# A change to a kernel

A Trainium2 kernel in raw Bass. Each change is traced through the code before it is run; then its result is given, and at the end why.

## The inputs

From the reference program:

~~~python
kernel_name = 'mk_lm_tower_d2_tok_ids1024_r4_85170c'
~~~

The reference program's inputs, by name, type and shape:

~~~text
x: int32 [8, 1024]
L0_tok_embed_table: float32 [64, 256]
L0_tok_conv_w: float32 [256, 256, 4]
L0_tok_conv_b: float32 [256]
L0_tok_norm_w: float32 [256]
L0_attn_conv_w: float32 [512, 256, 3]
L0_attn_conv_b: float32 [512]
L0_attn_in_w: float32 [512, 512]
L0_attn_in_b: float32 [512]
L0_attn_A_log: float32 [512, 16]
L0_attn_Dskip: float32 [512]
L0_attn_dt_w: float32 [512, 512]
L0_attn_dt_b: float32 [512]
L0_attn_Bp_w: float32 [16, 512]
L0_attn_Bp_b: float32 [16]
L0_attn_Cp_w: float32 [16, 512]
L0_attn_Cp_b: float32 [16]
L0_attn_out_w: float32 [256, 512]
L0_attn_out_b: float32 [256]
L0_ffn_gate_W: float32 [256, 4]
L0_ffn_gate_b: float32 [4]
L0_ffn_W1: float32 [4, 256, 256]
L0_ffn_b1: float32 [4, 256]
L0_ffn_g1: float32 [4, 256]
L0_ffn_be1: float32 [4, 256]
L0_ffn_W2: float32 [4, 256, 256]
L0_ffn_b2: float32 [4, 256]
L0_ffn_g2: float32 [4, 256]
L0_ffn_be2: float32 [4, 256]
L1_attn_W_qkv: float32 [256, 768]
L1_attn_W_o: float32 [256, 256]
L1_ffn_tile_sigs: float32 [8, 32]
L1_ffn_W: float32 [8, 256, 256]
L1_ffn_b: float32 [8, 256]
~~~

## The kernel

This version passes the check below. Parts that the changes do not touch are left out, as marked.

~~~python
from contextlib import ExitStack
import numpy as np
import concourse.bass as bass
from concourse import mybir
ALU = mybir.AluOpType
ACT = mybir.ActivationFunctionType
F32 = mybir.dt.float32
BF16 = mybir.dt.bfloat16
I32 = mybir.dt.int32
AX_X = mybir.AxisListType.X
P = 128
B = 8
S = 1024
D = 256
NT = S // P
DC = D // P
HALF = 512
NH = S // HALF
VOCAB = 64
TAPS = 4
E = 512
EC = E // P
NS = 16
K3 = 3
NE = 4
HEADS = 16
DH = 16
QUADS = HEADS // 4
TILES = 8
PDIM = 32
RMS_EPS = 1.1920929e-07
LN_EPS = 1e-05
MASKED = -1e30
class Signal:
    def __init__(self, sem, per_batch, start):
        self.sem, self.per_batch, self.start = sem, per_batch, start
    def at(self, b, n):
        return b * self.per_batch + (n + self.start)
class Chain:
    def __init__(self, eng, signal, base):
        self.eng, self.sem, self.base, self.n = eng, signal.sem, base, 0
    def step(self, ins):
        self.n += 1
        ins.then_inc(self.sem, 1)
    def settle(self):
        self.eng.wait_ge(self.sem, self.base + self.n)
MAX_GROUPS = [(i, c * HALF, min((i + 1) * P - c * HALF, HALF), (i * P) // HALF == c)
              for i in range(NT) for c in range(NH) if c * HALF < (i + 1) * P]
PROB_GROUPS = [(i, max(half * HALF, i * P), (half + 1) * HALF - max(half * HALF, i * P), i * P >= half * HALF)
               for half in range(NH) for i in range(NT) if i * P < (half + 1) * HALF]
def by_heads(groups, banks):
    units = []
    for group in groups:
        size = banks * (2 if group[2] <= HALF // 2 else 1)
        units += [(*group, tuple(range(j, j + size))) for j in range(0, 4, size)]
    return units
MAX_UNITS = by_heads(MAX_GROUPS, 1)
PROB_UNITS = by_heads(PROB_GROUPS, 2)
RAW = len(MAX_UNITS)
UNITS = len(PROB_UNITS)
HALF_UNITS = sum(t0 < HALF for i, t0, cols, diag, heads in PROB_UNITS)
SLOTS = 2
LAG = SLOTS
PROBS = 3
EARLY = 8
STACKS = 3
Q_PARTS = (0, 0, 1, 1, 0, 2)
K_PARTS = (0, 1, 0, 1, 2, 0)
STACK = DH * len(Q_PARTS)
SHIFT = 3
BIAS_ROWS = 96
PASS = 2 * NS
STEPS = NE * NT // 2
# ... lines 74 to 90 left out
FIRST = [("raw", 0, k) for k in range(RAW)] + [("rows", 0, 0)] + [("raw", 1, k) for k in range(EARLY)]
PLANS = [turn_plan(g) for g in range(QUADS)]
LAST = [("y", QUADS - 1, 1)]
SIDE = {unit: k for k, unit in enumerate(FIRST + [u for plan in PLANS for side in plan for u in side] + LAST)}
assert len(SIDE) == QUADS * (RAW + 1 + NH)
def side_bank(at):
    return 4 + at % 4 if at < RAW else at % 2
def build(nc, a, out):
    with ExitStack() as ctx:
        def sb(name, shape, dt=F32):
            return ctx.enter_context(nc.sbuf_tensor(name, shape, dt))
        def signal(name, per_batch=0, start=0):
            return Signal(ctx.enter_context(nc.semaphore(name)), per_batch, start)
        ident = sb("ident", [P, P])
# ... lines 105 to 141 left out
        xn = sb("xn", [P, NT, D])
        xT = sb("xT", [P, DC, S + 2])
        stats = sb("stats", [P, NT, 6])
        mv = sb("mv", [P, NT, 2])
        deviation = sb("deviation", [P, NT])
        rstd = sb("rstd", [P, NT])
# ... lines 148 to 155 left out
        gate = sb("gate", [P, NT, NE])
# ... lines 157 to 195 left out
        delta = buf_delta[:, :].rearrange("p (c s) -> p c s", c=EC)
        du = buf_du[:, :].rearrange("p (c s) -> p c s", c=EC)
        y = buf_y[:, :].rearrange("p (c s) -> p c s", c=EC)
        decay = buf_decay[:, :].rearrange("p (c s) -> p c s", c=EC)
        scan = buf_scan[:, :].rearrange("p (c s) -> p c s", c=4)
        drive = buf_u[:, 0:2 * S].rearrange("p (c s) -> p c s", c=2)
        c_rows = buf_u[:, 2 * S:4 * S].rearrange("p (c s) -> p c s", c=2)
# ... lines 203 to 224 left out
        qk_dram = nc.dram_tensor("qk_parts", (4, SHIFT, P, S), BF16, kind="Internal").ap()
        ps = ctx.enter_context(nc.psum_tensor("ps", [P, 8, HALF], F32))
        def heads_view(bank, cols, heads):
            if len(heads) == 2:
                return ps[:, bank:bank + 2, 0:cols]
            return ps[:, bank:bank + 2, :].rearrange("p r (h s) -> p (r h) s", h=2)[:, :, 0:cols]
        def raw_view(bank, cols, heads):
            return ps[:, bank, 0:len(heads) * (HALF // len(heads))]\
                .rearrange("p (h s) -> p h s", h=len(heads))[:, :, 0:cols]
        def probs_view(slot, cols, heads):
            if len(heads) == 2:
                return probs[:, slot, :, 0:cols]
            return probs[:, slot, :, :].rearrange("p r (h s) -> p (r h) s", h=2)[:, :, 0:cols]
        def tile_bank(i):
            return ps[:, i // 2, (i % 2) * D:(i % 2 + 1) * D]
        def span(i):
            return slice(1 + i * P, 1 + (i + 1) * P)
# ... lines 242 to 251 left out
        onehot_done = signal("onehot_done", 2)
# ... lines 253 to 258 left out
        ln_stats = signal("ln_stats", 4 * NT // 2)
        ln_dev = signal("ln_dev", 4 * NT // 2)
        ln_rstd = signal("ln_rstd", 4 * NT // 2)
        ln_norm = signal("ln_norm", 4 * NT)
# ... lines 263 to 269 left out
        sp_exp = signal("sp_exp", EC)
        sp_ln = signal("sp_ln", EC)
        delta_ready = signal("delta_ready", EC)
        du_ready = signal("du_ready", EC)
        y_init = signal("y_init", EC)
        bc_mm = signal("bc_mm", 1)
        bc_split = signal("bc_split", 1)
        b_rows_mm = signal("b_rows_mm", 2 * NS)
        c_rows_mm = signal("c_rows_mm", 2 * NS)
        c_rows_out = signal("c_rows_out", 2 * NS, start=1)
        decay_ready = signal("decay_ready", NS * EC, start=1)
        drive_ready = signal("drive_ready", NS * EC, start=1)
        scan_ready = signal("scan_ready", NS * EC, start=4)
        read_out = signal("read_out", NS * EC, start=4)
        y_added = signal("y_added", NS * EC, start=4)
        y_out = signal("y_out", EC)
        mix_mm = signal("mix_mm", NT // 2)
        gate_mm = signal("gate_mm", 1)
        gate_shift = signal("gate_shift", 1)
        gate_exp = signal("gate_exp", 1)
# ... lines 290 to 308 left out
        out_added = signal("out_added", STEPS)
# ... lines 310 to 334 left out
        routed = signal("routed", TILES, start=2)
# ... lines 336 to 349 left out
        ALL_IN = 16 * len(loads)
        def alone(eng):
            eng.sem_inc(passed.sem, 1)
# ... lines 353 to 360 left out
            def place_quad(b, g):
                for r, which in enumerate((Q_PARTS, K_PARTS)):
                    for m, t in enumerate(which):
                        src = qk_dram[2 * (g // 2) + r, t].rearrange("(q j d) s -> q d j s", q=2, j=4)[g % 2]
                        sp.dma_start(stack[g % STACKS][r][DH * m:DH * (m + 1), :, :], src).then_inc(placed[g].sem, 16)
            def place_rows(b, g):
                sp.wait_ge(side_read.sem, side_read.at(b, SIDE["rows", g, 0] + 1))
                for j in range(4):
                    sp.dma_start(stack[g % STACKS][0][STACK:STACK + SHIFT, j, :],
                                 max_rows[SHIFT * j:SHIFT * (j + 1), g % 2, :]).then_inc(rows_placed[g].sem, 16)
            def load_ids(b):
                for j in range(TAPS):
                    late = TAPS - 1 - j
                    half = slice((j % 2) * VOCAB, (j % 2 + 1) * VOCAB)
                    sp.dma_start(ids[half, j // 2, late:S],
                                 a["x"][b, 0:S - late].partition_broadcast(VOCAB)).then_inc(ids_in.sem, 16)
# ... lines 377 to 418 left out
        def _(pool):
# ... lines 420 to 430 left out
            pool.wait_ge(prep_dve.sem, PREP_DVE)
            pool.memset(ids[:, :, 0:TAPS - 1], -1).then_inc(ids_clear.sem, 1)
            with pool.Fori(0, B) as b:
                for q in range(2):
                    with pool.Fori(0, NS // 2) as m:
                        for k in range(2):
                            for j in range(2):
                                pool.wait_ge(c_rows_out.sem, c_rows_out.at(b, q * NS + k + 1) + m * 2)
                                pool.wait_ge(scan_ready.sem, scan_ready.at(b, PASS * q + 2 * k + j + 1) + m * 4)
                                nc.gpsimd.tensor_tensor(scan[:, 2 * k + j, :], scan[:, 2 * k + j, :], c_rows[:, k, :],
                                                        ALU.mult).then_inc(read_out.sem, 1)
                pool.wait_ge(mix_mm.sem, mix_mm.at(b, NT // 2))
                alone(pool)
# ... lines 444 to 481 left out
        def _(act):
# ... lines 483 to 489 left out
            def copy_turned(b, k, p):
                act.wait_ge(ln_turned.sem, ln_turned.at(b, k * 4 + p + 1))
                nc.scalar.activation(xT[:, :, 1 + 2 * P * p:1 + 2 * P * (p + 1)],
                                     ps[:, 6 + p % 2, :].rearrange("p (c s) -> p c s", c=DC),
                                     ACT.Copy).then_inc(xT_ready.sem, 1)
            def root(dst, src, scale, eps, done):
                nc.scalar.activation(dst, src, ACT.Sqrt, bias=eps[:, 0:1], scale=scale).then_inc(done.sem, 1)
            def norm_root(b, norm, p):
                tiles = slice(2 * p, 2 * p + 2)
                act.wait_ge(ln_stats.sem, ln_stats.at(b, norm * NT // 2 + p + 1))
                root(deviation[:, tiles], mv[:, tiles, 1], 1.0, ln_eps, ln_dev)
            def norm_and_turn(b, norm, k):
                for kind, p in (("root", 0), ("root", 1), ("root", 2), ("copy", 0), ("root", 3), ("copy", 1),
                                ("copy", 2), ("copy", 3)):
                    if kind == "root":
                        norm_root(b, norm, p)
                    else:
                        copy_turned(b, k, p)
            act.wait_ge(prep_dve.sem, PREP_DVE)
            with act.Fori(0, B) as b:
# ... lines 510 to 543 left out
                                             bias=1.0).then_inc(sp_ln.sem, 1)
                act.wait_ge(bc_split.sem, bc_split.at(b, 1))
                act.wait_ge(delta_ready.sem, delta_ready.at(b, EC))
                act.wait_ge(du_ready.sem, du_ready.at(b, EC))
                act.wait_ge(y_init.sem, y_init.at(b, EC))
                alone(act)
                def state_pair(q, m):
                    for k in range(2):
                        states = m * 2 + k
                        act.wait_ge(c_rows_mm.sem, c_rows_mm.at(b, q * NS + k + 1) + m * 2)
                        act.wait_ge(read_out.sem, read_out.at(b, PASS * q + 2 * k - 2) + m * 4)
                        nc.scalar.activation(c_rows[:, k, :], ps[:, 2:4, :].rearrange("p r s -> p (r s)"),
                                             ACT.Copy).then_inc(c_rows_out.sem, 1)
                        for j in range(2):
                            act.wait_ge(scan_ready.sem, scan_ready.at(b, PASS * q + 2 * k + j - 3) + m * 4)
                            alone(act)
                            c = 2 * q + j
                            nc.scalar.activation(decay[:, 2 * k + j, :], delta[:, c, :], ACT.Exp,
                                                 scale=neg_a[:, states, c:c + 1]).then_inc(decay_ready.sem, 1)
                def y_to_sbuf(q):
                    for j in range(2):
                        act.wait_ge(y_added.sem, y_added.at(b, PASS * (q + 1) - 1 + j))
                        nc.scalar.activation(y[:, 2 * q + j, :], ps[:, 4 + 2 * j:6 + 2 * j, :].rearrange("p r s -> p (r s)"),
                                             ACT.Copy).then_inc(y_out.sem, 1)
                for q in range(2):
                    state_pair(q, 0)
                    if q == 1:
                        y_to_sbuf(0)
                    with act.Fori(1, NS // 2) as m:
                        state_pair(q, m)
                y_to_sbuf(1)
                norm_and_turn(b, 1, 1)
                for k in range(STEPS + 2):
                    if k < STEPS:
                        act.wait_ge(hid_stats.sem, hid_stats.at(b, k + 1))
                        root(exp_dev[:, 0, k % 2, :], exp_mv[:, 0, k % 2, :, 1], 1.0, ln_eps, hid_dev)
                    if k == 0:
                        act.wait_ge(gate_shift.sem, gate_shift.at(b, 1))
                        nc.scalar.activation(gate[:, :, :], gate[:, :, :], ACT.Exp).then_inc(gate_exp.sem, 1)
                    if k >= 2:
                        s = k - 2
                        act.wait_ge(out_stats.sem, out_stats.at(b, s + 1))
# ... lines 586 to 594 left out
                            last = nc.scalar.activation(hid_T[:, s % 2, c, :], ps[:, 6 + s % 2, c * 2 * P:(c + 1) * 2 * P],
                                                        ACT.Relu, bias=be1[:, e, c:c + 1], scale=g1[:, e, c:c + 1])
                        last.then_inc(hid_ready.sem, 1)
                    if k == 2:
                        act.wait_ge(gate_turned.sem, gate_turned.at(b, 1))
                        nc.scalar.activation(gate_T, ps[0:NE, 4:6, :].rearrange("p r s -> p (r s)"),
                                             ACT.Copy).then_inc(gate_T_ready.sem, 1)
                norm_and_turn(b, 2, 2)
                for n in range(4):
                    act.wait_ge(qk_sum.sem, qk_sum.at(b, n + 1))
                    if n >= 2:
# ... lines 606 to 632 left out
        def _(pe):
# ... lines 634 to 670 left out
            def turn(b, k, norm):
                for p in range(NT // 2):
                    if norm is not None:
                        pe.wait_ge(ln_norm.sem, ln_norm.at(b, norm * NT + 2 * p + 2))
                    if p >= 2:
                        pe.wait_ge(xT_ready.sem, xT_ready.at(b, k * 4 + p - 1))
                    for c in range(DC):
                        for r in range(2):
                            last = nc.tensor.transpose(ps[:, 6 + p % 2, (2 * c + r) * P:(2 * c + r + 1) * P],
                                                       xn[:, 2 * p + r, c * P:(c + 1) * P], ident[:, :])
                    last.then_inc(ln_turned.sem, 1)
            with pe.Fori(0, B) as b:
                pe.wait_ge(onehot_done.sem, onehot_done.at(b, 2))
                for i in range(NT):
                    if i >= 2:
                        pe.wait_ge(tok_rot.sem, tok_rot.at(b, i - 1))
# ... lines 687 to 724 left out
                def state_rows(q, m, k):
                    states = m * 2 + k
                    pe.wait_ge(drive_ready.sem, drive_ready.at(b, PASS * q + 2 * k) + m * 4)
                    for half in range(NH):
                        last = mm(ps[:, half, :], pick_state[:, states, :],
                                  bc_parts[:, half * HALF:(half + 1) * HALF], start=True, stop=True)
                    last.then_inc(b_rows_mm.sem, 1)
                    pe.wait_ge(c_rows_out.sem, c_rows_out.at(b, q * NS + k) + m * 2)
                    for half in range(NH):
                        last = mm(ps[:, 2 + half, :], pick_state[:, states + NS, :],
                                  bc_parts[:, half * HALF:(half + 1) * HALF], start=True, stop=True)
                    last.then_inc(c_rows_mm.sem, 1)
                def add_shares(q, m, k, stop=False):
                    for j in range(2):
                        pe.wait_ge(read_out.sem, read_out.at(b, PASS * q + 2 * k + j + 1) + m * 4)
                        alone(pe)
                        for half in range(NH):
                            last = mm(ps[:, 4 + 2 * j + half, :], ident[:, :],
                                      scan[:, 2 * k + j, half * HALF:(half + 1) * HALF], start=False, stop=stop)
                        last.then_inc(y_added.sem, 1)
                def start_y(q):
                    for j in range(2):
                        for half in range(NH):
                            mm(ps[:, 4 + 2 * j + half, :], ident[:, :],
                               y[:, 2 * q + j, half * HALF:(half + 1) * HALF], start=True, stop=False)
                for q in range(2):
                    for k in range(2):
                        state_rows(q, 0, k)
                        if q == 1:
                            add_shares(0, NS // 2 - 1, k, stop=(k == 1))
                    if q == 0:
                        pe.wait_ge(y_init.sem, y_init.at(b, EC))
                    else:
                        pe.wait_ge(y_out.sem, y_out.at(b, 2))
                    alone(pe)
                    start_y(q)
                    with pe.Fori(1, NS // 2) as m:
                        for k in range(2):
                            state_rows(q, m, k)
                            add_shares(q, m - 1, k)
                pe.wait_ge(drive_ready.sem, drive_ready.at(b, NS * EC))
                pe.wait_ge(c_rows_out.sem, c_rows_out.at(b, 2 * NS))
                alone(pe)
                for p in range(NT // 2):
# ... lines 769 to 848 left out
                def project(n, bank, before):
                    if before:
                        pe.wait_ge(qk_turned.sem, qk_turned.at(b, before))
                    for m in range(4):
                        swap, half = m // 2, m % 2
                        for c in range(DC):
                            last = mm(ps[:, bank + m, :], w_qk[:, c, 2 * n + swap, :],
                                      xT[:, c, 1 + half * HALF:1 + (half + 1) * HALF],
                                      start=(c == 0), stop=(c == DC - 1))
                    last.then_inc(qk_mm.sem, 1)
# ... lines 859 to 962 left out
        def _(dve):
# ... lines 964 to 1010 left out
                    own.step(tt(bias_f, bias_f, bias_part, ALU.subtract))
                own.settle()
            assert own.n == PREP_DVE, own.n
            def layer_norm(b, k, prepare):
                for p in range(NT // 2 + 1):
                    if p < NT // 2:
                        prepare(p)
                        dve.drain()
                        for i in (2 * p, 2 * p + 1):
                            nc.vector.bn_stats(stats[:, i, :], h[:, i, :])
                        dve.drain()
                        for i in (2 * p, 2 * p + 1):
                            last = nc.vector.bn_aggr(mv[:, i, :], stats[:, i, :])
                        last.then_inc(ln_stats.sem, 1)
                    if p > 0:
                        pair = slice(2 * p - 2, 2 * p)
                        dve.wait_ge(ln_dev.sem, ln_dev.at(b, k * NT // 2 + p))
                        nc.vector.reciprocal(rstd[:, pair], deviation[:, pair]).then_inc(ln_rstd.sem, 1)
                        dve.wait_ge(ln_rstd.sem, ln_rstd.at(b, k * NT // 2 + p))
                        for i in (2 * p - 2, 2 * p - 1):
                            ts(xn[:, i, :], h[:, i, :], mv[:, i, 0:1], rstd[:, i:i + 1], ALU.subtract,
                               ALU.mult).then_inc(ln_norm.sem, 1)
            all_h = h[:, :, :].rearrange("p i n -> p (i n)")
            with dve.Fori(0, B) as b:
                dve.wait_ge(ids_in.sem, ids_in.at(b, 16 * TAPS))
                for c in range(2):
                    ts(onehot[:, c, :], ids[:, c, :], vocab_col[:, 0:1], None, ALU.is_equal)\
                        .then_inc(onehot_done.sem, 1)
                dve.wait_ge(trig_in.sem, trig_in.at(b, 16))
                for i in range(NT):
                    dve.wait_ge(tok_mm.sem, tok_mm.at(b, i + 1))
                    tt(rotated[:, i % 2, :], ps[:, i % 2, :], trig[:, i, :], ALU.mult).then_inc(tok_rot.sem, 1)
                    dve.wait_ge(tok_rot.sem, tok_rot.at(b, i + 1))
                    tt(xn[:, i, :], rotated[:, i % 2, 0:D], rotated[:, i % 2, D:2 * D],
                       ALU.add).then_inc(tok_sum.sem, 1)
                dve.wait_ge(stored.sem, stored.at(b, 0))
                alone(dve)
                def scale_tokens(p):
                    tiles = slice(2 * p, 2 * p + 2)
                    dve.wait_ge(tok_root.sem, tok_root.at(b, p + 1))
                    nc.vector.reciprocal(tok_scale[:, tiles], tok_rms[:, tiles]).then_inc(tok_rec.sem, 1)
                    dve.wait_ge(tok_rec.sem, tok_rec.at(b, p + 1))
                    for i in (2 * p, 2 * p + 1):
                        nc.vector.scalar_tensor_tensor(h[:, i, :], xn[:, i, :], tok_scale[:, i:i + 1], norm_w[:, :],
                                                       ALU.mult, ALU.mult)
                layer_norm(b, 0, scale_tokens)
                def finish_delta(c):
                    dve.wait_ge(sp_ln.sem, sp_ln.at(b, c + 1))
                    dve.wait_ge(dt_relu.sem, dt_relu.at(b, NH * (c + 1)))
                    tt(delta[:, c, :], delta[:, c, :], du[:, c, :], ALU.add).then_inc(delta_ready.sem, 1)
                    dve.wait_ge(delta_ready.sem, delta_ready.at(b, c + 1))
                    tt(du[:, c, :], delta[:, c, :], u[:, c, :], ALU.mult).then_inc(du_ready.sem, 1)
                dve.wait_ge(bc_mm.sem, bc_mm.at(b, 1))
                ts(bc_full, ps[0:2 * NS, 4:6, :].rearrange("p r s -> p (r s)"), bc_b[:, 0:1], None, ALU.add)
                dve.drain()
# ... lines 1066 to 1083 left out
                    finish_delta(c - 2)
                for c in (2, 3):
                    finish_delta(c)
                dve.wait_ge(du_ready.sem, du_ready.at(b, EC))
                dve.wait_ge(dt_mm.sem, dt_mm.at(b, EC * NH))
                dve.wait_ge(y_init.sem, y_init.at(b, EC))
                alone(dve)
                for q in range(2):
                    with dve.Fori(0, NS // 2) as m:
                        for k in range(2):
                            dve.wait_ge(b_rows_mm.sem, b_rows_mm.at(b, q * NS + k + 1) + m * 2)
                            for j in range(2):
                                dve.wait_ge(scan_ready.sem, scan_ready.at(b, PASS * q + 2 * k + j - 1) + m * 4)
                                tt(drive[:, j, :], du[:, 2 * q + j, :], ps[:, 0:2, :].rearrange("p r s -> p (r s)"),
                                   ALU.mult).then_inc(drive_ready.sem, 1)
                            for j in range(2):
                                at = PASS * q + 2 * k + j + 1
                                dve.wait_ge(y_added.sem, y_added.at(b, at - 4) + m * 4)
                                dve.wait_ge(decay_ready.sem, decay_ready.at(b, at) + m * 4)
                                dve.wait_ge(drive_ready.sem, drive_ready.at(b, at) + m * 4)
                                nc.vector.tensor_tensor_scan(scan[:, 2 * k + j, :], decay[:, 2 * k + j, :],
                                                             drive[:, j, :], 0.0, ALU.mult,
                                                             ALU.add).then_inc(scan_ready.sem, 1)
                def add_product(made):
                    def add(p):
                        dve.wait_ge(made.sem, made.at(b, p + 1))
                        tt(all_h[:, p * HALF:(p + 1) * HALF], all_h[:, p * HALF:(p + 1) * HALF], ps[:, p, :], ALU.add)
                    return add
                layer_norm(b, 1, add_product(mix_mm))
                def statistics(layer, s, made, done):
                    dve.wait_ge(made.sem, made.at(b, s + 1))
                    for r in range(2):
                        nc.vector.bn_stats(exp_bn[:, layer, s % 2, r, :],
                                           ps[:, 2 * layer + s % 2, r * D:(r + 1) * D])
                    dve.drain()
                    for r in range(2):
                        last = nc.vector.bn_aggr(exp_mv[:, layer, s % 2, r, :], exp_bn[:, layer, s % 2, r, :])
                    last.then_inc(done.sem, 1)
                def normalise(layer, s, dst, done):
                    for r in range(2):
                        last = ts(dst[:, s % 2, r, :], ps[:, 2 * layer + s % 2, r * D:(r + 1) * D],
                                  exp_mv[:, layer, s % 2, r, 0:1], exp_rstd[:, layer, s % 2, r:r + 1],
                                  ALU.subtract, ALU.mult)
                    last.then_inc(done.sem, 1)
                def expert_stage(k):
                    s = k - 2
                    if k < STEPS:
                        statistics(0, k, hid_mm, hid_stats)
                    if s >= 0:
                        statistics(1, s, out_mm, out_stats)
                    if k < STEPS:
                        if k >= 2:
                            dve.wait_ge(hid_turned.sem, hid_turned.at(b, k - 1))
                        dve.wait_ge(hid_dev.sem, hid_dev.at(b, k + 1))
                        nc.vector.reciprocal(exp_rstd[:, 0, k % 2, :], exp_dev[:, 0, k % 2, :]).then_inc(hid_rstd.sem, 1)
                        dve.wait_ge(hid_rstd.sem, hid_rstd.at(b, k + 1))
                        normalise(0, k, z1, hid_norm)
                    if s >= 0:
                        dve.wait_ge(out_dev.sem, out_dev.at(b, s + 1))
                        nc.vector.reciprocal(exp_rstd[:, 1, s % 2, :], exp_dev[:, 1, s % 2, :]).then_inc(out_rstd.sem, 1)
                        dve.wait_ge(out_rstd.sem, out_rstd.at(b, s + 1))
                        tt(exp_rstd[:, 1, s % 2, :], exp_rstd[:, 1, s % 2, :],
                           gate[:, 2 * (s % 4):2 * (s % 4) + 2, s // (NT // 2)], ALU.mult).then_inc(out_gated.sem, 1)
                        if s >= 2:
                            dve.wait_ge(out_added.sem, out_added.at(b, s - 1))
                        dve.wait_ge(out_gated.sem, out_gated.at(b, s + 1))
                        normalise(1, s, z2, out_norm)
                all_xn = xn[:, :, :].rearrange("p i n -> p (i n)")
                dve.drain()
                tt(all_h, all_h, all_xn, ALU.add)
                expert_stage(0)
                dve.wait_ge(gate_mm.sem, gate_mm.at(b, 1))
                nc.vector.tensor_copy(scores4[:, :, :], ps[:, 4, 0:NT * NE].rearrange("p (i e) -> p i e", e=NE))
                dve.drain()
                nc.vector.tensor_reduce(top[:, :], scores4[:, :, :], AX_X, ALU.max)
# ... lines 1159 to 1171 left out
                dve.drain()
                dve.wait_ge(gate_exp.sem, gate_exp.at(b, 1))
                tt(gate[:, :, :], gate[:, :, :], rank[:, :, :], ALU.mult)
                dve.drain()
# ... lines 1176 to 1178 left out
                dve.drain()
                tt(gate[:, :, :], gate[:, :, :], top[:, :].unsqueeze(2).to_broadcast([P, NT, NE]), ALU.mult)
                dve.drain().then_inc(gate_ready.sem, 1)
                for k in range(1, STEPS + 2):
                    expert_stage(k)
                    if 3 <= k < 3 + NT // 2:
                        p = k - 3
                        dve.wait_ge(be_mm.sem, be_mm.at(b, p + 1))
                        tt(all_h[:, p * HALF:(p + 1) * HALF], all_h[:, p * HALF:(p + 1) * HALF], ps[:, 4 + p % 2, :],
                           ALU.add).then_inc(be_added.sem, 1)
                def last_added(p):
                    dve.wait_ge(out_added.sem, out_added.at(b, STEPS - NT // 2 + p + 1))
                    alone(dve)
                layer_norm(b, 2, last_added)
                for n in range(4):
                    dve.wait_ge(att_in.sem, att_in.at(b, 48))
                    dve.wait_ge(qk_mm.sem, qk_mm.at(b, n + 1))
# ... lines 1196 to 1261 left out
                dve.drain()
                tt(all_h, all_h, route_b[:, :, :].rearrange("p i n -> p (i n)"), ALU.add)
                dve.drain()
                with dve.Fori(0, TILES // 2) as m:
                    for k in range(2):
                        dve.wait_ge(route_mm.sem, route_mm.at(b, k + 1) + m * 2)
                        for i in range(NT):
                            last = nc.vector.scalar_tensor_tensor(
                                h[:, i, :], ps[:, 4 * k + i // 2, (i % 2) * D:(i % 2 + 1) * D],
                                route[:, i, bass.ds(m * 2 + k, 1)], h[:, i, :], ALU.mult, ALU.add)
                        last.then_inc(routed.sem, 1)
                        dve.wait_ge(routed.sem, routed.at(b, k + 1) + m * 2)
                dve.drain().then_inc(h_final.sem, 1)
PREP_MM = K3 * DC + 5
PREP_ROUTE = 4 + 2 * TILES
PREP_DVE = PREP_ROUTE + 19
def constants():
    f32 = np.float32
    def bf16_bits(x):
        return (np.ascontiguousarray(x, f32).view(np.uint32) >> 16).astype(np.uint16)
# ... lines 1282 to 1292 left out
    both = np.concatenate([np.cos(emb), np.sin(emb) * sign], axis=1).astype(f32)
    c["c_trig"] = both.reshape(NT, P, 2 * D).transpose(1, 0, 2).copy()
    half = DH // 2
# ... lines 1296 to 1299 left out
    c["c_head_rot"] = np.tile(rows, (P // DH, 1, 1))
# ... lines 1301 to 1312 left out
    def chunks(w):
        return w.reshape(-1, P, w.shape[1]).transpose(1, 0, 2)
    def column(v):
        return v.reshape(-1, P).T
    swap = np.arange(D) ^ 1
    both = np.concatenate([np.arange(D), swap])
# ... lines 1319 to 1355 left out
def kernel(**inputs):
    import concourse.bacc as bacc
    from concourse.bass_utils import run_bass_kernel_spmd
    arrays = layouts({k: np.asarray(v) for k, v in inputs.items()})
    arrays.update(constants())
    nc = bacc.Bacc("TRN2", target_bir_lowering=False, num_devices=1)
    aps = {k: nc.dram_tensor(f"in_{k}", v.shape, mybir.dt.from_np(v.dtype), kind="ExternalInput").ap()
           for k, v in arrays.items()}
    out = nc.dram_tensor("out_h", (B, S, D), F32, kind="ExternalOutput").ap()
    build(nc, aps, out)
    r = run_bass_kernel_spmd(nc, [{f"in_{k}": v for k, v in arrays.items()}], core_ids=[0])
    return r.results[0]["out_h"]
~~~

## The check

Each version is built for the chip and then run in the instruction-level simulator with its race detector on. The run must end, and the outputs must be finite and agree with the reference within bounds. A version can fail by a data race, a semaphore race, a deadlock, NaN or inf, wrong values, a read of memory that it has not written, or a refusal by the build. The simulator fills memory that was never written with NaN and refuses most reads of bytes that still belong to an earlier tile.

## Change 1, to the kernel above

~~~diff
--- before.py
+++ after.py
@@ -270,7 +270,8 @@
         sp_exp = signal("sp_exp", EC)
         sp_ln = signal("sp_ln", EC)
         delta_ready = signal("delta_ready", EC)
-        du_ready = signal("du_ready", EC)
+        du_ready = signal("du_ready", 2)
+        du_rest = signal("du_rest", 2)
         y_init = signal("y_init", EC)
         bc_mm = signal("bc_mm", 1)
         bc_split = signal("bc_split", 1)
@@ -431,6 +432,9 @@
             pool.wait_ge(prep_dve.sem, PREP_DVE)
             pool.memset(ids[:, :, 0:TAPS - 1], -1).then_inc(ids_clear.sem, 1)
             with pool.Fori(0, B) as b:
+                for c in (2, 3):
+                    pool.wait_ge(delta_ready.sem, delta_ready.at(b, c + 1))
+                    nc.gpsimd.tensor_tensor(du[:, c, :], delta[:, c, :], u[:, c, :], ALU.mult).then_inc(du_rest.sem, 1)
                 for q in range(2):
                     with pool.Fori(0, NS // 2) as m:
                         for k in range(2):
@@ -498,9 +502,9 @@
                 tiles = slice(2 * p, 2 * p + 2)
                 act.wait_ge(ln_stats.sem, ln_stats.at(b, norm * NT // 2 + p + 1))
                 root(deviation[:, tiles], mv[:, tiles, 1], 1.0, ln_eps, ln_dev)
-            def norm_and_turn(b, norm, k):
+            def norm_and_turn(b, norm, k, begun=0):
                 for kind, p in (("root", 0), ("root", 1), ("root", 2), ("copy", 0), ("root", 3), ("copy", 1),
-                                ("copy", 2), ("copy", 3)):
+                                ("copy", 2), ("copy", 3))[begun:]:
                     if kind == "root":
                         norm_root(b, norm, p)
                     else:
@@ -544,42 +548,32 @@
                                              bias=1.0).then_inc(sp_ln.sem, 1)
                 act.wait_ge(bc_split.sem, bc_split.at(b, 1))
                 act.wait_ge(delta_ready.sem, delta_ready.at(b, EC))
-                act.wait_ge(du_ready.sem, du_ready.at(b, EC))
                 act.wait_ge(y_init.sem, y_init.at(b, EC))
                 alone(act)
                 def state_pair(q, m):
                     for k in range(2):
                         states = m * 2 + k
-                        act.wait_ge(c_rows_mm.sem, c_rows_mm.at(b, q * NS + k + 1) + m * 2)
-                        act.wait_ge(read_out.sem, read_out.at(b, PASS * q + 2 * k - 2) + m * 4)
-                        nc.scalar.activation(c_rows[:, k, :], ps[:, 2:4, :].rearrange("p r s -> p (r s)"),
-                                             ACT.Copy).then_inc(c_rows_out.sem, 1)
                         for j in range(2):
                             act.wait_ge(scan_ready.sem, scan_ready.at(b, PASS * q + 2 * k + j - 3) + m * 4)
                             alone(act)
                             c = 2 * q + j
                             nc.scalar.activation(decay[:, 2 * k + j, :], delta[:, c, :], ACT.Exp,
                                                  scale=neg_a[:, states, c:c + 1]).then_inc(decay_ready.sem, 1)
-                def y_to_sbuf(q):
-                    for j in range(2):
-                        act.wait_ge(y_added.sem, y_added.at(b, PASS * (q + 1) - 1 + j))
-                        nc.scalar.activation(y[:, 2 * q + j, :], ps[:, 4 + 2 * j:6 + 2 * j, :].rearrange("p r s -> p (r s)"),
-                                             ACT.Copy).then_inc(y_out.sem, 1)
+                        if q == 0:
+                            act.wait_ge(du_ready.sem, du_ready.at(b, 2))
+                            act.wait_ge(du_rest.sem, du_rest.at(b, 2))
+                        act.wait_ge(c_rows_mm.sem, c_rows_mm.at(b, q * NS + k + 1) + m * 2)
+                        act.wait_ge(read_out.sem, read_out.at(b, PASS * q + 2 * k - 2) + m * 4)
+                        nc.scalar.activation(c_rows[:, k, :], ps[:, 2:4, :].rearrange("p r s -> p (r s)"),
+                                             ACT.Copy).then_inc(c_rows_out.sem, 1)
                 for q in range(2):
-                    state_pair(q, 0)
-                    if q == 1:
-                        y_to_sbuf(0)
-                    with act.Fori(1, NS // 2) as m:
+                    with act.Fori(0, NS // 2) as m:
                         state_pair(q, m)
-                y_to_sbuf(1)
                 norm_and_turn(b, 1, 1)
                 for k in range(STEPS + 2):
                     if k < STEPS:
                         act.wait_ge(hid_stats.sem, hid_stats.at(b, k + 1))
                         root(exp_dev[:, 0, k % 2, :], exp_mv[:, 0, k % 2, :, 1], 1.0, ln_eps, hid_dev)
-                    if k == 0:
-                        act.wait_ge(gate_shift.sem, gate_shift.at(b, 1))
-                        nc.scalar.activation(gate[:, :, :], gate[:, :, :], ACT.Exp).then_inc(gate_exp.sem, 1)
                     if k >= 2:
                         s = k - 2
                         act.wait_ge(out_stats.sem, out_stats.at(b, s + 1))
@@ -595,11 +589,16 @@
                             last = nc.scalar.activation(hid_T[:, s % 2, c, :], ps[:, 6 + s % 2, c * 2 * P:(c + 1) * 2 * P],
                                                         ACT.Relu, bias=be1[:, e, c:c + 1], scale=g1[:, e, c:c + 1])
                         last.then_inc(hid_ready.sem, 1)
+                    if k == 1:
+                        act.wait_ge(gate_shift.sem, gate_shift.at(b, 1))
+                        nc.scalar.activation(gate[:, :, :], gate[:, :, :], ACT.Exp).then_inc(gate_exp.sem, 1)
                     if k == 2:
                         act.wait_ge(gate_turned.sem, gate_turned.at(b, 1))
                         nc.scalar.activation(gate_T, ps[0:NE, 4:6, :].rearrange("p r s -> p (r s)"),
                                              ACT.Copy).then_inc(gate_T_ready.sem, 1)
-                norm_and_turn(b, 2, 2)
+                    if k >= STEPS:
+                        norm_root(b, 2, k - STEPS)
+                norm_and_turn(b, 2, 2, begun=2)
                 for n in range(4):
                     act.wait_ge(qk_sum.sem, qk_sum.at(b, n + 1))
                     if n >= 2:
@@ -680,6 +679,8 @@
                                                        xn[:, 2 * p + r, c * P:(c + 1) * P], ident[:, :])
                     last.then_inc(ln_turned.sem, 1)
             with pe.Fori(0, B) as b:
+                pe.wait_ge(routed.sem, routed.at(b, -1))
+                alone(pe)
                 pe.wait_ge(onehot_done.sem, onehot_done.at(b, 2))
                 for i in range(NT):
                     if i >= 2:
@@ -734,31 +735,25 @@
                         last = mm(ps[:, 2 + half, :], pick_state[:, states + NS, :],
                                   bc_parts[:, half * HALF:(half + 1) * HALF], start=True, stop=True)
                     last.then_inc(c_rows_mm.sem, 1)
-                def add_shares(q, m, k, stop=False):
+                def add_shares(q, m, k, start=False, stop=False):
                     for j in range(2):
                         pe.wait_ge(read_out.sem, read_out.at(b, PASS * q + 2 * k + j + 1) + m * 4)
                         alone(pe)
                         for half in range(NH):
                             last = mm(ps[:, 4 + 2 * j + half, :], ident[:, :],
-                                      scan[:, 2 * k + j, half * HALF:(half + 1) * HALF], start=False, stop=stop)
+                                      scan[:, 2 * k + j, half * HALF:(half + 1) * HALF], start=start, stop=stop)
                         last.then_inc(y_added.sem, 1)
-                def start_y(q):
-                    for j in range(2):
-                        for half in range(NH):
-                            mm(ps[:, 4 + 2 * j + half, :], ident[:, :],
-                               y[:, 2 * q + j, half * HALF:(half + 1) * HALF], start=True, stop=False)
                 for q in range(2):
                     for k in range(2):
                         state_rows(q, 0, k)
                         if q == 1:
                             add_shares(0, NS // 2 - 1, k, stop=(k == 1))
-                    if q == 0:
-                        pe.wait_ge(y_init.sem, y_init.at(b, EC))
-                    else:
+                    if q == 1:
                         pe.wait_ge(y_out.sem, y_out.at(b, 2))
-                    alone(pe)
-                    start_y(q)
-                    with pe.Fori(1, NS // 2) as m:
+                    for k in range(2):
+                        state_rows(q, 1, k)
+                        add_shares(q, 0, k, start=(k == 0))
+                    with pe.Fori(2, NS // 2) as m:
                         for k in range(2):
                             state_rows(q, m, k)
                             add_shares(q, m - 1, k)
@@ -1011,31 +1006,35 @@
                     own.step(tt(bias_f, bias_f, bias_part, ALU.subtract))
                 own.settle()
             assert own.n == PREP_DVE, own.n
+            def layer_norm_phase(b, k, prepare, p):
+                if p < NT // 2:
+                    prepare(p)
+                    dve.drain()
+                    for i in (2 * p, 2 * p + 1):
+                        nc.vector.bn_stats(stats[:, i, :], h[:, i, :])
+                    dve.drain()
+                    for i in (2 * p, 2 * p + 1):
+                        last = nc.vector.bn_aggr(mv[:, i, :], stats[:, i, :])
+                    last.then_inc(ln_stats.sem, 1)
+                if p > 0:
+                    pair = slice(2 * p - 2, 2 * p)
+                    dve.wait_ge(ln_dev.sem, ln_dev.at(b, k * NT // 2 + p))
+                    nc.vector.reciprocal(rstd[:, pair], deviation[:, pair]).then_inc(ln_rstd.sem, 1)
+                    dve.wait_ge(ln_rstd.sem, ln_rstd.at(b, k * NT // 2 + p))
+                    for i in (2 * p - 2, 2 * p - 1):
+                        ts(xn[:, i, :], h[:, i, :], mv[:, i, 0:1], rstd[:, i:i + 1], ALU.subtract,
+                           ALU.mult).then_inc(ln_norm.sem, 1)
             def layer_norm(b, k, prepare):
                 for p in range(NT // 2 + 1):
-                    if p < NT // 2:
-                        prepare(p)
-                        dve.drain()
-                        for i in (2 * p, 2 * p + 1):
-                            nc.vector.bn_stats(stats[:, i, :], h[:, i, :])
-                        dve.drain()
-                        for i in (2 * p, 2 * p + 1):
-                            last = nc.vector.bn_aggr(mv[:, i, :], stats[:, i, :])
-                        last.then_inc(ln_stats.sem, 1)
-                    if p > 0:
-                        pair = slice(2 * p - 2, 2 * p)
-                        dve.wait_ge(ln_dev.sem, ln_dev.at(b, k * NT // 2 + p))
-                        nc.vector.reciprocal(rstd[:, pair], deviation[:, pair]).then_inc(ln_rstd.sem, 1)
-                        dve.wait_ge(ln_rstd.sem, ln_rstd.at(b, k * NT // 2 + p))
-                        for i in (2 * p - 2, 2 * p - 1):
-                            ts(xn[:, i, :], h[:, i, :], mv[:, i, 0:1], rstd[:, i:i + 1], ALU.subtract,
-                               ALU.mult).then_inc(ln_norm.sem, 1)
+                    layer_norm_phase(b, k, prepare, p)
             all_h = h[:, :, :].rearrange("p i n -> p (i n)")
-            with dve.Fori(0, B) as b:
+            def match_words(b):
                 dve.wait_ge(ids_in.sem, ids_in.at(b, 16 * TAPS))
                 for c in range(2):
                     ts(onehot[:, c, :], ids[:, c, :], vocab_col[:, 0:1], None, ALU.is_equal)\
                         .then_inc(onehot_done.sem, 1)
+            match_words(0)
+            with dve.Fori(0, B) as b:
                 dve.wait_ge(trig_in.sem, trig_in.at(b, 16))
                 for i in range(NT):
                     dve.wait_ge(tok_mm.sem, tok_mm.at(b, i + 1))
@@ -1058,8 +1057,9 @@
                     dve.wait_ge(sp_ln.sem, sp_ln.at(b, c + 1))
                     dve.wait_ge(dt_relu.sem, dt_relu.at(b, NH * (c + 1)))
                     tt(delta[:, c, :], delta[:, c, :], du[:, c, :], ALU.add).then_inc(delta_ready.sem, 1)
-                    dve.wait_ge(delta_ready.sem, delta_ready.at(b, c + 1))
-                    tt(du[:, c, :], delta[:, c, :], u[:, c, :], ALU.mult).then_inc(du_ready.sem, 1)
+                    if c < 2:
+                        dve.wait_ge(delta_ready.sem, delta_ready.at(b, c + 1))
+                        tt(du[:, c, :], delta[:, c, :], u[:, c, :], ALU.mult).then_inc(du_ready.sem, 1)
                 dve.wait_ge(bc_mm.sem, bc_mm.at(b, 1))
                 ts(bc_full, ps[0:2 * NS, 4:6, :].rearrange("p r s -> p (r s)"), bc_b[:, 0:1], None, ALU.add)
                 dve.drain()
@@ -1084,26 +1084,37 @@
                     finish_delta(c - 2)
                 for c in (2, 3):
                     finish_delta(c)
-                dve.wait_ge(du_ready.sem, du_ready.at(b, EC))
+                dve.wait_ge(du_ready.sem, du_ready.at(b, 2))
                 dve.wait_ge(dt_mm.sem, dt_mm.at(b, EC * NH))
                 dve.wait_ge(y_init.sem, y_init.at(b, EC))
                 alone(dve)
+                def state_pair(q, m):
+                    for k in range(2):
+                        dve.wait_ge(b_rows_mm.sem, b_rows_mm.at(b, q * NS + k + 1) + m * 2)
+                        for j in range(2):
+                            dve.wait_ge(scan_ready.sem, scan_ready.at(b, PASS * q + 2 * k + j - 1) + m * 4)
+                            tt(drive[:, j, :], du[:, 2 * q + j, :], ps[:, 0:2, :].rearrange("p r s -> p (r s)"),
+                               ALU.mult).then_inc(drive_ready.sem, 1)
+                        for j in range(2):
+                            at = PASS * q + 2 * k + j + 1
+                            dve.wait_ge(y_added.sem, y_added.at(b, at - 4) + m * 4)
+                            dve.wait_ge(decay_ready.sem, decay_ready.at(b, at) + m * 4)
+                            dve.wait_ge(drive_ready.sem, drive_ready.at(b, at) + m * 4)
+                            nc.vector.tensor_tensor_scan(scan[:, 2 * k + j, :], decay[:, 2 * k + j, :],
+                                                         drive[:, j, :], 0.0, ALU.mult,
+                                                         ALU.add).then_inc(scan_ready.sem, 1)
+                def complete_y(q):
+                    for j in range(2):
+                        dve.wait_ge(y_added.sem, y_added.at(b, PASS * (q + 1) - 1 + j))
+                        tt(y[:, 2 * q + j, :], y[:, 2 * q + j, :],
+                           ps[:, 4 + 2 * j:6 + 2 * j, :].rearrange("p r s -> p (r s)"), ALU.add).then_inc(y_out.sem, 1)
                 for q in range(2):
-                    with dve.Fori(0, NS // 2) as m:
-                        for k in range(2):
-                            dve.wait_ge(b_rows_mm.sem, b_rows_mm.at(b, q * NS + k + 1) + m * 2)
-                            for j in range(2):
-                                dve.wait_ge(scan_ready.sem, scan_ready.at(b, PASS * q + 2 * k + j - 1) + m * 4)
-                                tt(drive[:, j, :], du[:, 2 * q + j, :], ps[:, 0:2, :].rearrange("p r s -> p (r s)"),
-                                   ALU.mult).then_inc(drive_ready.sem, 1)
-                            for j in range(2):
-                                at = PASS * q + 2 * k + j + 1
-                                dve.wait_ge(y_added.sem, y_added.at(b, at - 4) + m * 4)
-                                dve.wait_ge(decay_ready.sem, decay_ready.at(b, at) + m * 4)
-                                dve.wait_ge(drive_ready.sem, drive_ready.at(b, at) + m * 4)
-                                nc.vector.tensor_tensor_scan(scan[:, 2 * k + j, :], decay[:, 2 * k + j, :],
-                                                             drive[:, j, :], 0.0, ALU.mult,
-                                                             ALU.add).then_inc(scan_ready.sem, 1)
+                    state_pair(q, 0)
+                    if q == 1:
+                        complete_y(0)
+                    with dve.Fori(1, NS // 2) as m:
+                        state_pair(q, m)
+                complete_y(1)
                 def add_product(made):
                     def add(p):
                         dve.wait_ge(made.sem, made.at(b, p + 1))
@@ -1152,6 +1163,7 @@
                 dve.drain()
                 tt(all_h, all_h, all_xn, ALU.add)
                 expert_stage(0)
+                expert_stage(1)
                 dve.wait_ge(gate_mm.sem, gate_mm.at(b, 1))
                 nc.vector.tensor_copy(scores4[:, :, :], ps[:, 4, 0:NT * NE].rearrange("p (i e) -> p i e", e=NE))
                 dve.drain()
@@ -1179,17 +1191,20 @@
                 dve.drain()
                 tt(gate[:, :, :], gate[:, :, :], top[:, :].unsqueeze(2).to_broadcast([P, NT, NE]), ALU.mult)
                 dve.drain().then_inc(gate_ready.sem, 1)
-                for k in range(1, STEPS + 2):
+                def last_added(p):
+                    dve.wait_ge(out_added.sem, out_added.at(b, STEPS - NT // 2 + p + 1))
+                    alone(dve)
+                for k in range(2, STEPS + 2):
                     expert_stage(k)
                     if 3 <= k < 3 + NT // 2:
                         p = k - 3
                         dve.wait_ge(be_mm.sem, be_mm.at(b, p + 1))
                         tt(all_h[:, p * HALF:(p + 1) * HALF], all_h[:, p * HALF:(p + 1) * HALF], ps[:, 4 + p % 2, :],
                            ALU.add).then_inc(be_added.sem, 1)
-                def last_added(p):
-                    dve.wait_ge(out_added.sem, out_added.at(b, STEPS - NT // 2 + p + 1))
-                    alone(dve)
-                layer_norm(b, 2, last_added)
+                    if k >= STEPS:
+                        layer_norm_phase(b, 2, last_added, k - STEPS)
+                for p in range(2, NT // 2 + 1):
+                    layer_norm_phase(b, 2, last_added, p)
                 for n in range(4):
                     dve.wait_ge(att_in.sem, att_in.at(b, 48))
                     dve.wait_ge(qk_mm.sem, qk_mm.at(b, n + 1))
@@ -1262,6 +1277,7 @@
                 dve.drain()
                 tt(all_h, all_h, route_b[:, :, :].rearrange("p i n -> p (i n)"), ALU.add)
                 dve.drain()
+                match_words(b + 1)
                 with dve.Fori(0, TILES // 2) as m:
                     for k in range(2):
                         dve.wait_ge(route_mm.sem, route_mm.at(b, k + 1) + m * 2)
~~~

### Trace

1. Hunks in order.
   - Signals: `du_ready` goes from 4 to 2 per batch; `du_rest`, 2 per batch, is new.
   - Pool: writes `du[:, 2]` and `du[:, 3]` at the batch start.
   - ACT: `norm_and_turn` gains `begun`. Decays go before the `c_rows` copy, with `du_ready`/`du_rest` waits at q=0. `y_to_sbuf` goes. `gate_exp` moves to k=1. Roots 0 and 1 of norm 2 move into k=16, 17.
   - PE: a `routed` wait at the batch top. `start_y` goes; `start=(k == 0)` opens banks 4 to 7.
   - DVE: `layer_norm_phase`, `match_words`, `du` only for c<2, `complete_y`, `expert_stage(1)` before the gate, norm-2 phases 0 and 1 at k=16, 17, and `match_words(b + 1)` before the routing loop.

2. Pool's `du`. `delta_ready` is incremented by the DVE add that reads `delta[:, c]` and `du[:, c]`. Pool waits `delta_ready.at(b, c + 1)` and then overwrites `du[:, c]`, so that add is finished. All operands are SBUF, so GpSimd may take them. `u` chunks 2 and 3 share bytes with `c_rows` (`buf_u[:, 2*S:4*S]`). Can ACT overwrite them early? At q=0 each copy follows `du_rest.at(b, 2)`. `drive` covers chunks 0 and 1, whose products stay on DVE and are awaited by `du_ready.at(b, 2)`. DVE also keeps its `dt_mm` and `y_init` waits.

3. Does DVE at q=1 read Pool's `du[:, 2:4]` without a wait on `du_rest`? Scan 32 of q=0 waits `y_added` 28. PE's share 28 waits `read_out` 28, Pool's product waits `c_rows_out`, and ACT issued those copies after `du_rest`. DVE's first q=1 drive follows scan 32, and the chain runs through completion semaphores at every hop. It does not rest on Pool program order, which the Trainium skill (GPSIMD Engine Reference) says is no barrier between Q7 cores.

4. ACT loop, unit n = 32q+4m+2k+j+1. Decay waits scan n-4, the last reader of its slot: offset -3 at k=j=0. The copy of `c_rows[:, k]` waits `read_out` 32q+2k-2+4m. For m=1, k=0 this is 2, exactly the two reads of slot 0 in m=0. At m=0, q=0, k=0 it is -2+4=2, which is within the start offset. Does the new order block? Scans 1, 2 need decays 1, 2 only; the copy needs `c_rows_mm` 1, which PE issues with no scan needed. Decays 3, 4 follow the copy. PE's row set 2 needs drives 1, 2 and `c_rows_out` 1. It advances.

5. PE at q=0 issues rows (0,0), (0,1), then (1,0), shares 1, 2 with `start=True`, rows (1,1), shares 3, 4 with `start=False`, then m from 2 to 7. Share j writes banks 4+2j and 5+2j, one opening matmul per bank, so no other group's bits are cleared. The Trainium skill (PSUM) says `first_mm` clears the whole bank in the quadrants written; each bank holds a single group here. The removed `y_init` wait: share 1 needs `read_out` 1, hence scan 1, which follows DVE's `y_init` and `dt_mm` waits. Earlier use of banks 4 and 5 by `bc_mm` is therefore behind it.

6. Pass change. PE: rows 17, shares 29, 30, rows 18, shares 31, 32, then `y_out.at(b, 2)`. DVE: `state_pair(1, 0)` scans 33 to 36 wait `y_added` 29 to 32, then `complete_y(0)` gives `y_out` 2. Rows 18 need drive 34, issued ahead of scans 33, 34, and `c_rows_out` 17. ACT's copy 17 needs `read_out` 30, already obtainable. Scan 36 needs share 32, which needs only `read_out` 32. No cycle. The q=1 opening matmul follows DVE's reads of banks 4 to 7.

7. `complete_y` adds SBUF `y` and one PSUM operand, which is legal on VectorE. The initial y is added once, and the PE no longer adds it. At the end it waits `y_added` 63, 64. PE's last shares are in lines left out, but ACT formerly waited for the same counts, while DVE's next need was `mix_mm`; PE could not have depended on DVE there. `y_out` totals 4 per batch as before. Mix results go to banks 0 to 3, while `complete_y(1)` reads 4 to 7.

8. Gate order. DVE stage 1 has no `hid_turned` wait and needs `hid_dev` 2. ACT gives that at the head of k=1, before `gate_shift`. ACT then does its hidden-layer copy and `gate_exp`. DVE needs `gate_exp` only after both stages. Could PE require `gate_ready` before `hid_mm` 2 or the first hidden turn? Those PE lines are left out. The first read of `gate` by DVE is in stage 2, after the softmax.

9. Norm 2, STEPS=16. At k=16, phase 0 waits `out_added` 13, meaning step 12, the last expert of pair 0. Its `out_norm` was incremented at k=14. Phase 1 at k=17 waits 14, step 13. ACT at k=16 finishes `hid_ready` before root 0 waits `ln_stats` 9, so stage 17's `out_mm` 16 can come. DVE at k=17 increments `ln_stats` 10, then waits `ln_dev` 9, already due from ACT's k=16. `begun=2` drops exactly roots 0 and 1. Phases 2, 3 and 4 remain on DVE. Pool's outstanding additions at steps 14, 15 touch other h tiles.

10. PE's batch top: `routed.at(b, -1)` is 8b+1 with start 2. For b=1 it is 9, the same value as tile 6 of batch 0 (`routed.at(0, 1)+6` = 9). Tile 6 has k=0 and reads banks 0 to 3; the final tile reads 4 to 7. Token matmuls use `ps[:, i % 2, :]`, banks 0 and 1. For b=0 the value is 1, below the start count. From i=2 on, PE waits `tok_rot`, so two tiles at most run ahead.

11. `match_words(b + 1)`. The old one-hot is free, since DVE saw all eight `tok_mm`. Counts of `onehot_done`: 2 before the loop and 2 more near the end of each batch, so `onehot_done.at(b, 2)` is right. At b=7 DVE waits for `ids_in` of batch 8. Is a ninth load issued, and is each next load issued before the store of the current batch? `load_ids(b)` is a helper, but its calls and the layout of `x` are left out. If SP loaded ids only within their own batch after waiting `h_final`, b=0 would hang. The helper form fits `load_ids(0)` followed by `load_ids(b + 1)` within the loop, yet it does not prove that. The diff leaves SP alone. Whether `onehot` shares bytes with a buffer live at the routing stage also cannot be read.

12. Weighing. No printed line gives a race or wrong value. The scan, accumulation, norm and routing counts all agree. The riskiest new memory access is Pool's read of `u[:, 2:4]` beside `c_rows`, closed by `act.wait_ge(du_rest.sem, du_rest.at(b, 2))`. The main remaining risk is the unseen supply of ids for batch b+1, a hang if missing; PE's unseen gate order comes next. The forecast is a pass, with deadlock as the leading alternative.

Verdict before the run: it passes the check (chance of passing: 69 in 100).

### Result

The version passed the check.

## Why change 1 passed

A near version failed with a data race:

~~~text
PsumBankConflict: PSUM bank conflict (core 0): PE WRITE(ps) and the earlier DVE READ(ps) both use PSUM bank 0, partitions 0-31, and nothing orders them: the earlier instruction is DVE instruction #884 and engine PE is only synchronized with DVE instructions through #882.
[cut]
~~~

From that version to this one:

~~~diff
--- before.py
+++ after.py
@@ -680,4 +680,6 @@
                     last.then_inc(ln_turned.sem, 1)
             with pe.Fori(0, B) as b:
+                pe.wait_ge(routed.sem, routed.at(b, -1))
+                alone(pe)
                 pe.wait_ge(onehot_done.sem, onehot_done.at(b, 2))
                 for i in range(NT):
~~~

The riskiest spot is PSUM bank 0 where one batch hands over to the next. `match_words(b + 1)` now runs before DVE's routing loop. `onehot_done.at(b, 2)`, the wait that opens the next batch on PE, can therefore pass while DVE still reads routing products. In the original kernel the comparison came in the next iteration, after that loop and its final `routed` wait, so the same wait covered every routing read.

The added `pe.wait_ge(routed.sem, routed.at(b, -1))` restores the order. For batch 1 it asks for 8 - 1 + 2 = 9. Tile 6 of batch 0 reaches `routed.at(0, 1) + 6` = 3 + 6 = 9. Tile 6 has k=0 and is the last to read banks 0 to 3; tile 7 reads banks 4 to 7. Token products use banks 0 and 1. From the third one PE also waits on `tok_rot`, which DVE raises only after tile 7.

The near version differs only by this wait and its `alone(pe)`. Its message names a PE write and DVE read #884 on bank 0, with PE synchronized through #882. Likely #884 is one of the bank-0 routing reads; the message does not name the lines, and it does not say which DVE instruction #882 is. It may be a comparison or a routing read that an earlier PE wait covered, since PE's own routing lines are left out. The deciding rule is in the message and the Trainium skill's PSUM page: two engines' accesses to one bank and quadrant must be ordered.

On a chip. No chip run of this version is shown, and a pass in the simulator leaves that open.

The trace in hindsight. The forecast was right. Step 10 decided it: its value 9, tile 6 and the bank split all recount correctly, though it did not say that moving the one-hot comparison is what made the wait necessary. Step 8 is false in "The first read of `gate` by DVE is in stage 2": `tt(gate[:, :, :], gate[:, :, :], rank[:, :, :], ALU.mult)` reads it earlier, after `gate_exp`. The doubts in step 8 about PE's gate order and in step 11 about the ids for batch b+1 and the bytes of `onehot` rested on left-out lines; the run that ended clean settles them for the simulator. Step 9's naming of Pool for the `out_added` additions, and step 7's account of PE's last shares, also rested on lines not printed.

To carry over. When a producer's step is moved ahead of a loop, check which buffer reads its semaphore used to cover for the waiting engine. Then compute which tile's count the replacement wait reaches and which PSUM banks the remaining tiles still read.
